# A change to a kernel

A Trainium2 kernel in raw Bass. Each change is traced through the code before it is run; then its result is given, and at the end why.

## The inputs

From the reference program:

~~~python
kernel_name = 'mk_seq_postln_d2_jaxref_r4_e4bc2f'
~~~

The reference program's inputs, by name, type and shape:

~~~text
L0_attn_x: float32 [4, 1024, 256]
L0_attn_Wq: float32 [256, 256]
L0_attn_Wk: float32 [256, 256]
L0_attn_Wv: float32 [256, 256]
L0_attn_Wo: float32 [256, 256]
L0_ffn_W_router: float32 [256, 8]
L0_ffn_b_router: float32 [8]
L0_ffn_W1: float32 [8, 256, 1024]
L0_ffn_b1: float32 [8, 1024]
L0_ffn_W2: float32 [8, 1024, 256]
L0_ffn_b2: float32 [8, 256]
L1_attn_Wk: float32 [256, 32]
L1_attn_Wv: float32 [256, 32]
L1_attn_Wq: float32 [8, 256, 32]
L1_attn_Wp: float32 [256, 256]
L1_attn_bp: float32 [256]
L1_ffn_w1_w: float32 [1024, 256]
L1_ffn_w1_s: float32 [1024]
L1_ffn_w2_w: float32 [1024, 256]
L1_ffn_w2_s: float32 [1024]
L1_ffn_h1_w: float32 [1024, 1024]
L1_ffn_h1_s: float32 [1024]
L1_ffn_h2_w: float32 [1024, 1024]
L1_ffn_h2_s: float32 [1024]
L1_ffn_w3_w: float32 [256, 1024]
L1_ffn_w3_s: float32 [256]
~~~

## The kernel

This version passes the check below. Parts that the changes do not touch are left out, as marked.

~~~python
from contextlib import ExitStack
import concourse.bass as bass
from concourse import mybir
from concourse.alu_op_type import AluOpType as ALU
F32 = mybir.dt.float32
F32R = mybir.dt.float32r
BF16 = mybir.dt.bfloat16
I32 = mybir.dt.int32
U32 = mybir.dt.uint32
ACT = mybir.ActivationFunctionType
X = mybir.AxisListType.X
P = 128
EPS = 1e-5
PRIMED = 1
# ... lines 15 to 24 stand in the diff
    link(engine.tensor_scalar(v, v, EPS, None, ALU.add))
    link(engine.tensor_scalar(shifted, v.bitcast(I32), 1, None, ALU.logical_shift_right))
    link(engine.tensor_scalar(y.bitcast(I32), shifted, -1, 0x5F3759DF, ALU.mult, ALU.add))
def rsqrt_newton(engine, link, y, v, t):
    for _ in range(RSQRT_STEPS):
        link(engine.tensor_tensor(t, y, v, ALU.mult))
        link(engine.tensor_tensor(t, t, y, ALU.mult))
        link(engine.tensor_scalar(t, t, -0.5, 1.5, ALU.mult, ALU.add))
        link(engine.tensor_tensor(y, t, y, ALU.mult))
def rsqrt(nc, link, y, v, t, shifted):
    rsqrt_guess(nc.vector, link, y, v, shifted)
    for _ in range(RSQRT_STEPS):
        link(nc.vector.scalar_tensor_tensor(t, y, -0.5, v, ALU.mult, ALU.mult))
        link(nc.vector.tensor_tensor(t, t, y, ALU.mult))
        link(nc.vector.scalar_tensor_tensor(y, t, 1.5, y, ALU.add, ALU.mult))
FFN_PIECE = 1024
def ffn_phase(nc, flag, x_in, ffn_weights, s_cols, s3_row, out, ident_dram, split):
    T, D = x_in.shape
# ... lines 43 to 45 left out
    CH = 512
    NT = CH // P
    PAIRS = T // CH // 2
    WDT = F32R if split else F32
    name = "f" if split else "g"
    with ExitStack() as ctx:
        def sb(n, s, d=F32):
            return ctx.enter_context(nc.sbuf_tensor(name + n, s, d))
        primed = []
        ctx.callback(nc.clear_and_free_semaphores, primed)
        def sem(n):
            primed.append(nc.alloc_semaphore(name + n))
            return primed[-1]
# ... lines 59 to 62 left out
        ident = sb("ident", [P, P])
# ... lines 64 to 67 left out
        xT = [sb(f"xT{q}", [P, KD, CH], WDT) for q in range(parts)]
# ... lines 69 to 83 left out
        const_in, w_in, half_done, xT_hi_done, xT_done, up_ps, t_ready, g_done, hi_done = (sem(n) for n in (
# ... lines 85 to 93 left out
        y_ps, y_used, z_done, st_done, mv_done, chain, o_ready = (sem(n) for n in (
# ... lines 95 to 99 left out
        to = [w.rearrange("p k n -> p (k n)")[:, q:q + FFN_PIECE] for w in (w[:] for w in weights)
              for q in range(0, w.shape[1] * w.shape[2], FFN_PIECE)]
        upto = [sum(w.shape[1] * w.shape[2] for w in weights[:n + 1]) // FFN_PIECE for n in range(len(weights))]
        if split:
            stage = sb("stage", [P, 2, FFN_PIECE])
# ... lines 105 to 107 left out
        block = ctx.enter_context(nc.Block())
# ... lines 109 to 122 left out
        def _(sp):
            with guarded(sp):
                for j in range(2):
                    sp.dma_start(x[:, j], chunk_dram(x_in, j)).then_inc(x_loaded[j], 16)
                    if j == 0:
                        sp.dma_start(ident[:], ident_dram).then_inc(const_in, 16)
                sp.dma_start(scl[:], s_cols).then_inc(const_in, 16)
                sp.dma_start(s3[:], s3_row).then_inc(const_in, 16)
                if not split:
                    for n, dst in enumerate(to):
                        sp.dma_start(dst, pieces[n]).then_inc(w_in, 16)
                else:
                    for n in range(len(to)):
                        if n >= 2:
                            sp.wait_ge(rounded, PRIMED + n - 1)
                        sp.dma_start(stage[:, n % 2], pieces[n]).then_inc(stage_in[n % 2], 16)
                def store(i, j):
                    c = 2 * i + j
                    sp.wait_ge(o_ready, PRIMED + NT * (c + 1))
                    sp.dma_start(chunk_dram(out, c), o[:, j]).then_inc(o_out[j], 16)
                with sp.Fori(0, PAIRS - 1) as i:
                    for j in range(2):
                        sp.wait_ge(z_done, PRIMED + NT * (2 * i + j + 1))
                        sp.dma_start(x[:, j], chunk_dram(x_in, 2 * i + j + 2)).then_inc(x_loaded[j], 16)
                        store(i, j)
                for j in range(2):
                    store(PAIRS - 1, j)
                for j in range(2):
                    sp.wait_ge(o_out[j], PRIMED + 16 * PAIRS)
        @block.tensor
        def _(pe):
# ... lines 154 to 225 left out
        if split:
            @block.gpsimd
            def _(pool):
                def chunk(i, j, first, last):
                    c = 2 * i + j
                    for m in range(KF):
                        pool.wait_ge(hi_done, PRIMED + KF * c + m + 1)
                        nc.gpsimd.tensor_tensor(ha[1][:, m], g[:, m % 2], ha[0][:, m], ALU.subtract).then_inc(h0_done, 1)
                with guarded(pool):
                    each_chunk(pool, chunk)
        @block.scalar
        def _(act):
# ... lines 238 to 286 left out
        def _(dve):
# ... lines 288 to 307 left out
            def chunk(i, j, first, last):
# ... lines 309 to 312 left out
                for m in range(KF):
                    p = m % 2
                    dve.wait_ge(t_ready, PRIMED + KF * c + m + 1)
                    nc.vector.scalar_tensor_tensor(a[:, p], t[:, p], 1.0, up[m % 3][0][:], ALU.add, ALU.mult).then_inc(a_done, 1)
                    dve.wait_ge(a_done, PRIMED + KF * c + m + 1)
                    if split:
# ... lines 319 to 322 left out
                        nc.vector.scalar_tensor_tensor(g[:, p], up[m % 3][1][:], half[:, 1, m:m + 1], a[:, p],
                                                       ALU.mult, ALU.mult).then_inc(g_done, 1)
# ... lines 325 to 327 left out
                    nc.vector.scalar_tensor_tensor(ha[0][:, m], up[m % 3][1][:], half[:, 1, m:m + 1], a[:, p],
                                                   ALU.mult, ALU.mult).then_inc(g_done, 1)
                for layer in range(2):
                    dst = (hb, ha)[layer]
                    for m in range(KF):
                        if split:
# ... lines 334 to 339 left out
                            nc.vector.tensor_tensor(dst[1][:, m], g[:, m % 2], dst[0][:, m],
                                                    ALU.subtract).then_inc(split_done[layer], 1)
# ... lines 342 to 345 left out
                for n in range(NT):
# ... lines 347 to 350 left out
                    nc.vector.tensor_tensor(z[:, n], psY[p], s3[:], ALU.mult).then_inc(y_used, 1)
                    dve.wait_ge(y_used, PRIMED + NT * c + n + 1)
                    nc.vector.tensor_tensor(z[:, n], z[:, n], x[:, j, n, :], ALU.add).then_inc(z_done, 1)
                    dve.wait_ge(z_done, PRIMED + NT * c + n + 1)
                    nc.vector.bn_stats(st[:, n], z[:, n]).then_inc(st_done, 1)
                    dve.wait_ge(half_done, PRIMED + 2)
                    dve.wait_ge(st_done, PRIMED + NT * c + n + 1)
                    nc.vector.bn_aggr(mv[:, n], st[:, n]).then_inc(mv_done, 1)
                if last:
                    normalise(c, j, i)
            with guarded(dve):
                dve.wait_ge(const_in, PRIMED + N_CONST)
                nc.vector.tensor_scalar(half[:, 0], scl[:, 0], 0.5, None, ALU.mult).then_inc(half_done, 1)
                dve.wait_ge(half_done, PRIMED + 1)
                nc.vector.tensor_tensor(half[:, 1], half[:, 0], scl[:, 1], ALU.mult).then_inc(half_done, 1)
# ... lines 366 to 372 stand in the diff
    NT = SEQ // P
    HALF = SEQ // 2
    E = w_router.shape[2]
    GROUP = 4
# ... lines 377 to 381 left out
    SCALE = float(D) ** -0.5
    with ExitStack() as ctx:
        def sb(n, s, d=F32):
            return ctx.enter_context(nc.sbuf_tensor("a" + n, s, d))
        def psum(n, s):
            return ctx.enter_context(nc.psum_tensor("a" + n, s, F32))
        primed = []
        ctx.callback(nc.clear_and_free_semaphores, primed)
        def sem(n):
            primed.append(nc.alloc_semaphore("a" + n))
# ... lines 392 to 397 stand in the diff
        raw = [sb(f"raw{n}", [P, KD, D]) for n in range(4)]
        score_hi, score_lo, value_hi, value_lo = (sb(n, [P, KD, D], F32R) for n in ("sc_hi", "sc_lo", "va_hi", "va_lo"))
        xs = sb("xs", [P, KD, SEQ])
        xT_hi, xT_lo, qT_hi, qT_lo = (sb(n, [P, KD, SEQ], F32R) for n in ("xT_hi", "xT_lo", "qT_hi", "qT_lo"))
# ... lines 402 to 406 left out
        shifted = sb("shifted", [P, NT], I32)
# ... lines 408 to 420 left out
        slot_i = [sb(f"slot_i{c}", [P, NT], I32) for c in range(2)]
        S = [psum(f"S{n}", [P, SEQ]) for n in range(2)]
        PT = psum("PT", [P, 2, GROUP, P])
        O = psum("O", [P, D])
        misc = psum("misc", [P, 512])
# ... lines 426 to 440 stand in the diff
        prime(nc, [s for s in primed if s not in by_gpsimd])
        block = ctx.enter_context(nc.Block())
        def wait_alone(eng, semaphore, value):
            eng.wait_ge(semaphore, value)
# ... lines 445 to 450 stand in the diff
            with eng.Fori(1, batches - 1) as b:
                attention(b, True, True)
            attention(batches - 1, True, False)
            tail(batches - 1)
        @block.sync
        def _(sp):
            for d, s in raws:
                sp.dma_start(d[:], s).then_inc(const_in, 16)
            for d, s in loads:
                sp.dma_start(d, s).then_inc(const_in, 16)
            sp.wait_ge(const_in, PRIMED + N_CONST)
            def attention(b, earlier, later):
                sp.wait_ge(x_lo, PRIMED + b)
                sp.dma_start(xs[:], xT_in[b]).then_inc(xs_in, 16)
                sp.wait_ge(z_done, PRIMED + NT * b)
                sp.dma_start(xin[:], tokens(x_in, b)).then_inc(xin_in, 16)
                if earlier:
                    tail(b - 1)
# ... lines 469 to 475 stand in the diff
            def tail(b):
                wait_alone(pool, slot_done, PRIMED + 2 * b + 2)
                for c in range(2):
                    for t in range(NT):
                        pool.indirect_dma_start(
                            out=slots, out_offset=bass.IndirectOffsetOnAxis(ap=slot_i[c][:, t:t + 1], axis=0),
# ... lines 482 to 487 stand in the diff
            def three(ps, left, right, first, last):
                (lh, ll), (rh, rl) = left, right
                nc.tensor.matmul(ps, lh, rh, start=first, stop=False)
# ... lines 491 to 493 left out
            for pair in range(2):
                if pair:
                    pe.wait_ge(ab_lo, PRIMED + 1)
                for m in range(KD):
                    for k in range(KD):
                        last = nc.tensor.matmul(misc[:, m * D:(m + 1) * D], raw[2 * pair][:, k, m * P:(m + 1) * P],
# ... lines 500 to 537 left out
            def transpose_rows(b, j):
                if j == 0:
                    pe.wait_ge(xn_done, PRIMED + b + 1)
                    pe.wait_ge(slot_done, PRIMED + 2 * b)
# ... lines 542 to 604 left out
        def _(act):
            for pair, hi in enumerate((score_hi, value_hi)):
                act.wait_ge(ab_ps, PRIMED + pair + 1)
                nc.scalar.activation(hi[:].rearrange("p k d -> p (k d)"), misc[:], ACT.Copy,
                                     scale=SCALE if pair == 0 else 1.0).then_inc(ab_hi, 1)
            def rows_out(b, j):
                act.wait_ge(t_ps, PRIMED + TRANSPOSES * b + j + 1)
                nc.scalar.activation(x1T[:, :, 2 * j * P:(2 * j + 2) * P], misc[:].rearrange("p (k t) -> p k t", k=KD),
                                     ACT.Copy).then_inc(t_ev, 1)
# ... lines 614 to 616 left out
            def x_high(b):
                act.wait_ge(xs_in, PRIMED + 16 * b + 16)
                act.wait_ge(s_ps, PRIMED + NT * b)
                nc.scalar.activation(xT_hi[:], xs[:], ACT.Copy).then_inc(x_hi, 1)
            def attention(b, earlier, later):
                for m in range(KD):
                    act.wait_ge(q_ps, PRIMED + 2 * b + m + 1)
                    nc.scalar.activation(qT_hi[:, m, :], S[m][:], ACT.Copy).then_inc(q_hi, 1)
                for half in range(2):
                    src = (PTf, S[0][:])[half]
                    act.wait_ge(v_ps, PRIMED + 2 * b + half + 1)
                    nc.scalar.activation(v_hi[:, half * NT // 2:(half + 1) * NT // 2, :].rearrange("p t d -> p (t d)"), src,
                                         ACT.Copy).then_inc(v_hi_done, 1)
# ... lines 630 to 637 left out
                for i in range(NT):
# ... lines 639 to 642 left out
                    for g, (n0, n1) in enumerate(groups[i]):
# ... lines 644 to 647 left out
                        nc.scalar.activation(pT_hi[:, g % 4, :n1 - n0, :], PT[:, g % 2, :n1 - n0, :],
                                             ACT.Copy).then_inc(pt_hi, 1)
# ... lines 650 to 652 left out
                    x_high(b + 1)
            def tail(b):
                for j in range(TRANSPOSES):
                    rows_out(b, j)
# ... lines 657 to 662 stand in the diff
            dve.wait_ge(const_in, PRIMED + N_CONST)
            nc.vector.tensor_copy(ident_bf[:], ident[:])
            nc.vector.tensor_copy(mask_bf[:], z[:, 0, :P])
            for pair, (hi, lo) in enumerate(((score_hi, score_lo), (value_hi, value_lo))):
                dve.wait_ge(ab_hi, PRIMED + pair + 1)
                nc.vector.scalar_tensor_tensor(lo[:].rearrange("p k d -> p (k d)"), misc[:], SCALE if pair == 0 else 1.0,
                                               hi[:].rearrange("p k d -> p (k d)"), ALU.mult, ALU.subtract).then_inc(ab_lo, 1)
            nc.vector.memset(cum[:, NT, :], 0.0).then_inc(chain, 1)
            def make_tail(b):
                n_link = [0]
                def link(ins, alone=False):
                    n_link[0] += 1
                    ins.then_inc(chain, 1)
                    (wait_alone if alone else lambda e, s, v: e.wait_ge(s, v))(dve, chain, PRIMED + LINKS * b + n_link[0] + 1)
                def choose():
# ... lines 678 to 686 left out
                    nc.vector.tensor_tensor(gap[:], top[:, :, 1], top[:, :, 0], ALU.subtract).then_inc(gap_done, 1)
# ... lines 688 to 691 left out
                    ins.then_inc(top_done, 1)
                    dve.wait_ge(top_done, PRIMED + b + 1)
                    nc.vector.tensor_tensor(both[:], oh[0][:], oh[1][:], ALU.add).then_inc(both_done, 1)
                def place():
# ... lines 696 to 708 left out
                    for c in range(2):
                        rank = route["rank"][c][:, bass.ds(b * NT, NT)]
                        keep = route["onehot"][c][:, bass.ds(b * NT, NT), :]
                        nc.vector.tensor_copy(keep, oh[c][:]).then_inc(chain, 1)
# ... lines 713 to 719 left out
                    link(nc.vector.tensor_copy(route["count"][:], cum[:, NT, :]))
# ... lines 721 to 729 left out
            def attention(b, earlier, later):
# ... lines 731 to 741 left out
                if earlier:
                    dve.wait_ge(x1_st, PRIMED + 16 * (b - 1))
                    dve.wait_ge(scattered, PRIMED + b - 1)
# ... lines 745 to 748 left out
                def residual(i):
                    dve.wait_ge(ex, PRIMED + NT * b + i + 1)
                    nc.vector.reciprocal(recip[:, i:i + 1], rowsum[:, i:i + 1]).then_inc(recip_done, 1)
# ... lines 752 to 755 left out
                    dve.wait_ge(recip_done, PRIMED + NT * b + i + 1)
                    nc.vector.scalar_tensor_tensor(z[:, i], O[:], recip[:, i:i + 1], xin[:, i], ALU.mult,
                                                   ALU.add).then_inc(z_done, 1)
                    dve.wait_ge(z_done, PRIMED + NT * b + i + 1)
                    nc.vector.bn_stats(st[:, i], z[:, i]).then_inc(st_done, 1)
                row_max(0)
                for i in range(NT):
                    if i + 1 < NT:
                        row_max(i + 1)
                    for g, (n0, n1) in enumerate(groups[i]):
                        g += first_group[i]
                        dve.wait_ge(pt_hi, PRIMED + NG * b + g + 1)
                        nc.vector.tensor_tensor(pT_lo[:, g % 4, :n1 - n0, :], PT[:, g % 2, :n1 - n0, :],
                                                pT_hi[:, g % 4, :n1 - n0, :], ALU.subtract).then_inc(pt_lo, 1)
# ... lines 770 to 778 left out
                wait_alone(dve, st_done, PRIMED + NT * b + NT)
                for i in range(NT):
                    ins = nc.vector.bn_aggr(mv[:, i], st[:, i])
                def link(ins):
                    n_link[0] += 1
                    ins.then_inc(mv_done, 1)
                    dve.wait_ge(mv_done, PRIMED + (2 + RSQRT_LINKS) * b + n_link[0])
# ... lines 786 to 789 left out
            def tail(b):
                dve.wait_ge(x1_st, PRIMED + 16 * b)
                dve.wait_ge(scattered, PRIMED + b)
                normalised()
                choose, place = make_tail(b)
                choose()
# ... lines 796 to 871 stand in the diff
    F = WN // (2 * KD)
    KF = F // P
    U = 256
    NH = U // P
    MAX_UNITS = most_tokens // U
    GROUP = 4
    MOST = results.shape[0] // U - 1
    with ExitStack() as ctx:
        def sb(n, s, d=F32):
            return ctx.enter_context(nc.sbuf_tensor("e" + n, s, d))
        def psum(n, s):
            return ctx.enter_context(nc.psum_tensor("e" + n, s, F32))
        primed = []
        ctx.callback(nc.clear_and_free_semaphores, primed)
        def sem(n):
# ... lines 887 to 895 stand in the diff
        xT_lo = sb("xT_lo", [P, KD, U], F32R)
        h = sb("h", [P, 4, U])
        h_hi = sb("h_hi", [P, KF, U], F32R)
        h_lo = sb("h_lo", [P, KF, U], F32R)
# ... lines 900 to 904 left out
        staged = sem("staged")
        bias_in = [sem(f"bias_in{b}") for b in range(2)]
        hi_done = sem("hi_done")
        lo_done = sem("lo_done")
# ... lines 909 to 915 left out
        h_done = sem("h_done")
        y_ps = sem("y_ps")
        y_done = sem("y_done")
        y_out = sem("y_out")
        unwatched = {n.engine: sem(f"unwatched{q}") for q, n in
                     enumerate((nc.sync, nc.gpsimd, nc.tensor, nc.scalar, nc.vector))}
        by_gpsimd = [staged, *bias_in]
        prime(nc, [s for s in primed if s not in by_gpsimd])
        block = ctx.enter_context(nc.Block())
        def w1(buf, k, m):
            return buf[:, k * F + m * P:k * F + (m + 1) * P]
        def w2(buf, k):
            return buf[:, KD * F + k * D:KD * F + (k + 1) * D]
        def wait_alone(eng, semaphore, value):
            eng.wait_ge(semaphore, value)
            eng.sem_inc(unwatched[eng.engine], 1)
        def for_units(eng, per_expert, per_unit):
            with eng.Fori(0, E // 2) as pair:
                for b in range(2):
                    e = 2 * pair + b
                    before = eng.value_load(units[0:1, bass.ds(e + 1, 1)], min_val=0, max_val=MOST)
                    upto = eng.value_load(units[0:1, bass.ds(e + 2, 1)], min_val=0, max_val=MOST)
                    per_expert(e, b, before, upto)
                    with eng.Fori(before, before + MAX_UNITS, GROUP) as g0:
                        with eng.If(g0 < upto):
                            with eng.Fori(g0, g0 + GROUP) as g:
                                with eng.If(g < upto):
                                    per_unit(e, b, g - before, g)
        @block.sync
        def _(sp):
            sp.dma_start(ident[:], ident_dram).then_inc(ident_in, 16)
            def per_unit(e, b, t, g):
                sp.wait_ge(xT_ps, PRIMED + g)
                row = nc.s_assert_within(e * capacity + t * U, 0, E * capacity - U, skip_runtime_bounds_check_because="g stays within the units counted")
                sp.dma_start(x[:], slots[bass.ds(row, U), :].rearrange("(n p) d -> p n d", p=P)).then_inc(x_in, 16)
            for_units(sp, lambda *_: None, per_unit)
            total = sp.value_load(units[0:1, E + 1:E + 2], min_val=0, max_val=MOST)
            sp.wait_ge(xT_ps, PRIMED + total)
            sp.dma_start(x[:], slots[0:U, :].rearrange("(n p) d -> p n d", p=P)).then_inc(x_in, 16)
# ... lines 955 to 975 stand in the diff
                for k in range(KD):
                    for n in range(NH):
# ... lines 978 to 984 stand in the diff
                    if m < 4:
                        pe.wait_ge(h_done, PRIMED + KF * g)
                    else:
                        pe.wait_ge(h_act, PRIMED + KF * g + m - 3)
                    for k in range(KD):
                        for n, (w, v) in enumerate(((w_hi, xT_hi), (w_hi, xT_lo), (w_lo, xT_hi))):
                            last = nc.tensor.matmul(psH[m % 4][:], w1(w[b], k, m), v[:, k, :], start=(k == 0 and n == 0),
                                                    stop=(k == KD - 1 and n == 2))
                    last.then_inc(h_ps, 1)
                pe.wait_ge(x_in, PRIMED + 16 * g + 32)
                transposes()
                pe.wait_ge(y_done, PRIMED + NH * g + 1)
                for n in range(NH):
                    for k in range(KF):
                        if n == 0:
                            pe.wait_ge(h_done, PRIMED + KF * g + k + 1)
                        for q, (v, w) in enumerate(((h_hi, w_hi), (h_lo, w_hi), (h_hi, w_lo))):
                            last = nc.tensor.matmul(psY[n][:], v[:, k, n * P:(n + 1) * P], w2(w[b], k),
                                                    start=(k == 0 and q == 0), stop=(k == KF - 1 and q == 2))
                last.then_inc(y_ps, 1)
            pe.wait_ge(ident_in, PRIMED + 16)
            pe.wait_ge(x_in, PRIMED + 16)
            transposes()
            for_units(pe, per_expert, per_unit)
        @block.scalar
        def _(act):
            def store(g):
                act.wait_ge(y_done, PRIMED + NH * g + 1)
                act.dma_start(results[bass.ds(nc.s_assert_within(g * U, 0, MOST * U, skip_runtime_bounds_check_because="g stays within the units counted"), U), :].rearrange("(n p) d -> p n d", p=P), y[:]).then_inc(y_out, 16)
            def per_expert(e, b, before, upto):
                wait_alone(act, bias_in[b], 8 * (e - b) + 16)
            def per_unit(e, b, t, g):
                for m in range(KF):
                    act.wait_ge(h_ps, PRIMED + KF * g + m + 1)
                    if m >= 4:
                        act.wait_ge(h_done, PRIMED + KF * g + m - 3)
                    nc.scalar.activation(h[:, m % 4], psH[m % 4][:], ACT.Relu, bias=bias[:, b, m:m + 1]).then_inc(h_act, 1)
                    if m == 3:
                        store(g)
            for_units(act, per_expert, per_unit)
            total = act.value_load(units[0:1, E + 1:E + 2], min_val=0, max_val=MOST)
            store(total)
            wait_alone(act, y_out, PRIMED + 16 * total + 16)
        @block.vector
        def _(dve):
            def transposed(g):
                dve.wait_ge(xT_ps, PRIMED + g + 1)
                nc.vector.tensor_copy(xT_hi[:], psT[:]).then_inc(xT_hi_done, 1)
                dve.wait_ge(xT_hi_done, PRIMED + g + 1)
                nc.vector.tensor_tensor(xT_lo[:], psT[:], xT_hi[:], ALU.subtract).then_inc(xT_done, 1)
            def per_expert(e, b, before, upto):
                wait_alone(dve, bias_in[b], 8 * (e - b) + 16)
            def per_unit(e, b, t, g):
                for m in range(KF):
                    dve.wait_ge(h_act, PRIMED + KF * g + m + 1)
                    nc.vector.tensor_copy(h_hi[:, m], h[:, m % 4]).then_inc(h_hi_done, 1)
                    dve.wait_ge(h_hi_done, PRIMED + KF * g + m + 1)
                    nc.vector.tensor_tensor(h_lo[:, m], h[:, m % 4], h_hi[:, m], ALU.subtract).then_inc(h_done, 1)
                transposed(g + 1)
                dve.wait_ge(y_ps, PRIMED + g + 1)
                dve.wait_ge(y_out, PRIMED + 16 * g + 16)
                for n in range(NH):
                    nc.vector.tensor_tensor(y[:, n], psY[n][:], bias[:, b, KF:], ALU.add).then_inc(y_done, 1)
            nc.vector.memset(y[:], 0.0).then_inc(y_done, 1)
            dve.wait_ge(ident_in, PRIMED + 16)
            transposed(0)
            for_units(dve, per_expert, per_unit)
def heads_phase(nc, x1_in, results, route, wkv3, wq, wp, bp_row, ident_dram, mask_dram, maskT_dram, x3_out,
                batches, ffn_weights, flag):
    T, D = x1_in.shape
# ... lines 1055 to 1066 left out
    with ExitStack() as ctx:
        def sb(n, s, d=F32):
            return ctx.enter_context(nc.sbuf_tensor("m" + n, s, d))
        def psum(n, s):
            return ctx.enter_context(nc.psum_tensor("m" + n, s, F32))
        primed = []
        ctx.callback(nc.clear_and_free_semaphores, primed)
        def sem(n):
            primed.append(nc.alloc_semaphore("m" + n))
            return primed[-1]
        ident, ident_bf, mask_bf, maskT_bf = (sb(n, [P, P], d) for n, d in (
# ... lines 1078 to 1085 left out
        x1 = sb("x1", [P, NT, D])
# ... lines 1087 to 1122 left out
        (const_in, setup, x1_ld, rows_ready, x2_done, res_done, t_ps, t_hi, t_lo, kv_ps, kv_sb, k_hi, k_lo, v_ps,
         v_done, q_ps, q_hi, q_lo, s_ps, mx, nm_ps, nm_hi, nm_lo, st_ps, ex, pv_ps, o_used, att_done, pr_ps, z_done, chain,
         x3_done, x3_st, st_done, stA_done, check_hi, compared, miss_done, total_ps, flag_done) = (sem(n) for n in names)
# ... lines 1126 to 1129 left out
        unwatched = {n.engine: sem(f"unwatched{q}") for q, n in
                     enumerate((nc.sync, nc.gpsimd, nc.tensor, nc.scalar, nc.vector))}
        loads = [(ident[:], ident_dram), (z[:, 0, :P], mask_dram), (z[:, 1, :P], maskT_dram), (wkv_raw[:], wkv3), (wq_raw[:], wq), (wp_sb[:], wp), (bp[:], bp_row)]
# ... lines 1133 to 1138 left out
        SCORES_AT = {0: (0, 1), 1: (2,), 2: (3,), 3: (4,), 4: (5,), 5: (6,), 6: (7,)}
        MAX_AT = 8
        ROWS_AT = {0: 0, 1: 1}
        Q_AT = {4: 0, 6: 1}
        PIECE = SEQ // 4
        assert HEADS == 8 and NT == 8
        by_gpsimd = [*y_in, *nm_in, *q_in]
        prime(nc, [s for s in primed if s not in by_gpsimd])
        block = ctx.enter_context(nc.Block())
        def wait_alone(eng, semaphore, value):
            eng.wait_ge(semaphore, value)
            eng.sem_inc(unwatched[eng.engine], 1)
        def tokens(ap, b):
            return ap.rearrange("(b t p) d -> b p t d", t=NT, p=P)[b]
        def each_sequence(eng, body):
            body(0, False, True)
            with eng.Fori(1, batches - 1) as b:
                body(b, True, True)
            body(batches - 1, True, False)
        def of_head(b, h):
            return HEADS_IN[h % QB] * b + h // QB + 1
        @block.sync
        def _(sp):
            sp.dma_start(x1[:], tokens(x1_in, 0)).then_inc(x1_ld, 16)
            for d, s in loads:
                sp.dma_start(d, s).then_inc(const_in, 16)
            def store(b):
                sp.wait_ge(x3_done, PRIMED + b + 1)
                sp.dma_start(tokens(x3_out, b), out_row[:]).then_inc(x3_st, 16)
            def sequence(b, earlier, more):
                if more:
                    sp.wait_ge(x2_done, PRIMED + b + 1)
                    sp.dma_start(x1[:], tokens(x1_in, b + 1)).then_inc(x1_ld, 16)
                for h in range(HEADS):
                    n = HEADS * b + h
                    if earlier or h >= 2:
                        sp.wait_ge(compared, PRIMED + n - 1)
                    sp.dma_start(checked[:, h % 2], ffn_weights[:, bass.ds(n * CHECK, CHECK)]).then_inc(check_in[h % 2], 16)
                    if earlier and h == 3:
                        store(b - 1)
            each_sequence(sp, sequence)
            store(batches - 1)
            sp.wait_ge(x3_st, PRIMED + 16 * batches)
        @block.gpsimd
        def _(pool):
# ... lines 1184 to 1234 left out
        def _(pe):
# ... lines 1236 to 1360 left out
        def _(act):
# ... lines 1362 to 1417 left out
        def _(dve):
# ... lines 1419 to 1516 left out
            def sequence(b, earlier, more):
# ... lines 1518 to 1578 left out
                for i in range(NT):
# ... lines 1580 to 1582 left out
                    nc.vector.tensor_tensor(z[:, i], S[i % 2][:, :D], res[:, i], ALU.add).then_inc(z_done, 1)
                    dve.wait_ge(z_done, PRIMED + NT * b + i + 1)
                    nc.vector.bn_stats(st[:, i], z[:, i]).then_inc(st_done, 1)
                if not more:
                    dve.wait_ge(st_done, PRIMED + NT * batches)
# ... lines 1588 to 1591 left out
            LINKS = 4 + 2 * NT + 8 + 2 * (2 + RSQRT_LINKS)
            each_sequence(dve, sequence)
            dve.wait_ge(total_ps, PRIMED + 1)
            nc.vector.tensor_scalar(flag[0:1, 0:1], ST[0][:1, :1], 0.0, None, ALU.is_gt).then_inc(flag_done, 1)
            dve.wait_ge(flag_done, PRIMED + 1)
def model_program(nc, t, out):
    T, D = t["x"].shape
    batches = t["xT"].shape[0]
    experts = t["expert_weights"].shape[0]
    tiles = T // P
    capacity = T + UNIT
    most_units = (2 * T) // UNIT + experts - 1
    x1, x3 = (nc.dram_tensor(n, [T, D], F32, kind="Internal").ap() for n in ("x1_dram", "x3_dram"))
    slots = nc.dram_tensor("slots_dram", [experts * capacity, D], F32, kind="Internal").ap()
    results = nc.dram_tensor("results_dram", [(most_units + 1) * UNIT, D], F32, kind="Internal").ap()
    with ExitStack() as ctx:
        def sb(n, s, d=F32):
            return ctx.enter_context(nc.sbuf_tensor(n, s, d))
        weights_inexact = sb("weights_inexact", [1, 1], I32)
        with ExitStack() as routing:
            def rsb(n, s, d=F32):
                return routing.enter_context(nc.sbuf_tensor(n, s, d))
# ... lines 1614 to 1629 stand in the diff
            ffn_phase(nc, weights_inexact, x3, t["ffn_weights"], t["ffn_scales"], t["w3_scales"], out,
                      t["ident"], split)
def kernel(**inputs):
    import numpy as np
# ... lines 1634 to 1637 left out
    B, S, D = a["L0_attn_x"].shape
    E, _, F = a["L0_ffn_W1"].shape
    def rows(w):
        return w.reshape(-1, P, *w.shape[1:]).swapaxes(0, 1)
# ... lines 1642 to 1677 left out
~~~

## The check

Each version is built for the chip and then run in the instruction-level simulator with its race detector on. The run must end, and the outputs must be finite and agree with the reference within bounds. A version can fail by a data race, a semaphore race, a deadlock, NaN or inf, wrong values, a read of memory that it has not written, or a refusal by the build. The simulator fills memory that was never written with NaN and refuses most reads of bytes that still belong to an earlier tile.

## Change 1, to the kernel above

~~~diff
--- before.py
+++ after.py
@@ -15,10 +15,15 @@
 UNIT = 256
 def prime(nc, semaphores):
     with nc.Block() as block:
-        @block.gpsimd
-        def _(pool):
-            for semaphore in semaphores:
-                pool.sem_inc(semaphore, PRIMED)
+        def share(n):
+            def raise_by_one(eng):
+                for semaphore in semaphores[n::4]:
+                    eng.sem_inc(semaphore, PRIMED)
+            return raise_by_one
+        block.gpsimd(share(0))
+        block.sync(share(1))
+        block.scalar(share(2))
+        block.vector(share(3))
 RSQRT_STEPS = 3
 RSQRT_LINKS = 3 + 3 * RSQRT_STEPS
 def rsqrt_guess(engine, link, y, v, shifted):
@@ -366,7 +371,7 @@
                 dve.wait_ge(half_done, PRIMED + 2)
                 each_chunk(dve, chunk)
 def attend_and_route_phase(nc, x_in, xT_in, wqT, wkT, wvT, wo, w_router, b_router, consts, route, x1_out, slots,
-                           batches, capacity):
+                           batches, capacity, units, starts_dram, results, first_expert, expert_weights):
     T, D = x_in.shape
     KD = D // P
     SEQ = T // batches
@@ -392,6 +397,15 @@
             return primed[-1]
         ident, ident_bf, mask_bf, before_me, all_ones = (sb(n, [P, P], d) for n, d in (
             ("ident", F32), ("ident_bf", BF16), ("mask_bf", BF16), ("before_me", F32), ("all_ones", F32)))
+        starts = sb("starts", [P, T // UNIT])
+        begun = sb("begun", [P, E, T // UNIT])
+        taken = sb("taken", [P, E])
+        before = sb("before", [P, E + 2])
+        first_row = sb("first_row", [P, E])
+        count_i = sb("count_i", [1, E], I32)
+        zeros = sb("zeros", [P, UNIT // P, D])
+        by_expert = sb("by_expert", [P, T // P, E])
+        row_f = sb("row_f", [P, T // P])
         iota_e = sb("iota_e", [P, E])
         br = sb("br", [P, E])
         wr = sb("wr", [P, KD, E])
@@ -426,15 +440,18 @@
         PTf = PT[:].rearrange("p a b c -> p (a b c)")
         names = ("const_in xs_in xin_in ab_ps ab_hi ab_lo x_hi x_lo q_ps q_hi q_lo v_ps v_hi v_lo s_ps mx ex pt_ps pt_hi "
                  "pt_lo o_ps z_done chain ln_chain xn_done t_ps t_ev lg_ps both_done px_ps gap_done e_done slot_done sc_out scattered x1_st "
-                 "st_done recip_done top_done mv_done").split()
+                 "st_done recip_done top_done mv_done zeros_done counted zeros_out "
+                 "unreached_out step first_in first_hi first_lo").split()
         (const_in, xs_in, xin_in, ab_ps, ab_hi, ab_lo, x_hi, x_lo, q_ps, q_hi, q_lo, v_ps, v_hi_done, v_lo_done, s_ps, mx,
          ex, pt_ps, pt_hi, pt_lo, o_ps, z_done, chain, ln_chain, xn_done, t_ps, t_ev, lg_ps, both_done, px_ps, gap_done, e_done,
-         slot_done, sc_out, scattered, x1_st, st_done, recip_done, top_done, mv_done) = (sem(n) for n in names)
+         slot_done, sc_out, scattered, x1_st, st_done, recip_done, top_done, mv_done, zeros_done, counted,
+         zeros_out, unreached_out, step, first_in, first_hi, first_lo) = (sem(n) for n in names)
         unwatched = {n.engine: sem(f"unwatched{q}") for q, n in
                      enumerate((nc.sync, nc.gpsimd, nc.tensor, nc.scalar, nc.vector))}
         loads = [(ident[:], consts["ident"]), (z[:, 0, :P], consts["mask"]),
                  (before_me[:], consts["before_me"]), (all_ones[:], consts["all_ones"]), (iota_e[:], consts["iota_e"]),
-                 (br[:], b_router), (wr[:], w_router)]
+                 (br[:], b_router), (wr[:], w_router),
+                 (starts[:], starts_dram)]
         raws = list(zip(raw, (wqT, wkT, wvT, wo)))
         N_CONST = 16 * (len(loads) + len(raws))
         by_gpsimd = [sc_out]
@@ -445,6 +462,7 @@
             eng.sem_inc(unwatched[eng.engine], 1)
         def tokens(ap, b):
             return ap.rearrange("(b t p) d -> b p t d", t=NT, p=P)[b]
+        SURE_UNITS = 2 * T // UNIT
         TRANSPOSES = NT // 2
         def each_sequence(eng, attention, tail):
             attention(0, False, True)
@@ -469,7 +487,19 @@
             def tail(b):
                 sp.wait_ge(xn_done, PRIMED + b + 1)
                 sp.dma_start(tokens(x1_out, b), xn[:]).then_inc(x1_st, 16)
+            sp.wait_ge(zeros_done, PRIMED + 1)
+            for n in range(SURE_UNITS + 1, results.shape[0] // UNIT):
+                sp.dma_start(results[n * UNIT:(n + 1) * UNIT, :].rearrange("(n p) d -> p n d", p=P), zeros[:]
+                             ).then_inc(unreached_out, 16)
+            sp.dma_start(first_expert[0][:], expert_weights[0]).then_inc(first_in, 16)
             each_sequence(sp, attention, tail)
+            sp.wait_ge(counted, PRIMED + 1)
+            for e in range(E):
+                n = sp.value_load(count_i[0:1, e:e + 1], min_val=0, max_val=T)
+                sp.dma_start(slots[bass.ds(e * capacity + n, UNIT), :].rearrange("(n p) d -> p n d", p=P), zeros[:]
+                             ).then_inc(zeros_out, 16)
+            sp.wait_ge(zeros_out, PRIMED + 16 * E)
+            sp.wait_ge(unreached_out, PRIMED + 16 * (results.shape[0] // UNIT - SURE_UNITS - 1))
             sp.wait_ge(x1_st, PRIMED + 16 * batches)
         @block.gpsimd
         def _(pool):
@@ -482,6 +512,7 @@
                             in_=xn[:, t, :], in_offset=None).then_inc(sc_out, 16)
                 pool.wait_ge(sc_out, 16 * 2 * NT * (b + 1))
                 pool.sem_inc(scattered, 1)
+            nc.gpsimd.memset(zeros[:], 0.0).then_inc(zeros_done, 1)
             each_sequence(pool, lambda b, earlier, later: tail(b - 1) if earlier else None, tail)
         @block.tensor
         def _(pe):
@@ -657,6 +688,8 @@
                 weights(b)
             x_high(0)
             each_sequence(act, attention, tail)
+            act.wait_ge(first_in, PRIMED + 16)
+            nc.scalar.activation(first_expert[1][:], first_expert[0][:], ACT.Copy).then_inc(first_hi, 1)
         @block.vector
         def _(dve):
             LINKS = 1 + 1 + 1 + 1 + 2 + 1 + NT + 1 + 2 * 4 + 1
@@ -796,76 +829,31 @@
                 place()
             x_low(0)
             each_sequence(dve, attention, tail)
-def plan_phase(nc, route, units, starts_dram, slots, results, capacity, unit):
-    E = route["count"].shape[1]
-    D = slots.shape[1]
-    TILES = route["rank"][0].shape[1]
-    STARTS = starts_dram.shape[1]
-    with ExitStack() as ctx:
-        def sb(n, s, d=F32):
-            return ctx.enter_context(nc.sbuf_tensor("p" + n, s, d))
-        def sem(n):
-            return ctx.enter_context(nc.semaphore("p" + n))
-        starts = sb("starts", [P, STARTS])
-        begun = sb("begun", [P, E, STARTS])
-        taken = sb("taken", [P, E])
-        before = sb("before", [P, E + 2])
-        first_row = sb("first_row", [P, E])
-        count_i = sb("count_i", [1, E], I32)
-        zeros = sb("zeros", [P, unit // P, D])
-        by_expert = sb("by_expert", [P, TILES, E])
-        row_f = sb("row_f", [P, TILES])
-        starts_in, zeros_done, counted, zeros_out, unreached_out, step = (sem(n) for n in ("starts_in", "zeros_done", "counted",
-                                                                            "zeros_out",
-                                                                                           "unreached_out", "step"))
-        prime(nc, [])
-        block = ctx.enter_context(nc.Block())
-        @block.sync
-        def _(sp):
-            sp.dma_start(starts[:], starts_dram).then_inc(starts_in, 16)
-            sp.wait_ge(counted, 1)
-            sp.wait_ge(zeros_done, 1)
-            for e in range(E):
-                n = sp.value_load(count_i[0:1, e:e + 1], min_val=0, max_val=TILES * P)
-                sp.dma_start(slots[bass.ds(e * capacity + n, unit), :].rearrange("(n p) d -> p n d", p=P), zeros[:]
-                             ).then_inc(zeros_out, 16)
-            sp.wait_ge(zeros_out, 16 * E)
-        sure_units = 2 * TILES * P // unit
-        most_units = results.shape[0] // unit - 1
-        @block.scalar
-        def _(act):
-            act.wait_ge(zeros_done, 1)
-            for n in range(sure_units + 1, most_units + 1):
-                act.dma_start(results[n * unit:(n + 1) * unit, :].rearrange("(n p) d -> p n d", p=P), zeros[:]
-                              ).then_inc(unreached_out, 16)
-            act.wait_ge(unreached_out, 16 * (most_units - sure_units))
-        @block.gpsimd
-        def _(pool):
-            nc.gpsimd.memset(zeros[:], 0.0).then_inc(zeros_done, 1)
-        @block.vector
-        def _(dve):
             steps = [0]
             def then(ins):
                 steps[0] += 1
                 ins.then_inc(step, 1)
-                dve.wait_ge(step, steps[0])
+                dve.wait_ge(step, PRIMED + steps[0])
+            dve.wait_ge(chain, PRIMED + LINKS * batches + 1)
             nc.vector.tensor_copy(count_i[:], route["count"][0:1, :]).then_inc(counted, 1)
-            dve.wait_ge(starts_in, 16)
-            then(nc.vector.tensor_tensor(begun[:], route["count"][:].unsqueeze(2).to_broadcast([P, E, STARTS]),
-                                         starts[:].unsqueeze(1).to_broadcast([P, E, STARTS]), ALU.is_gt))
+            then(nc.vector.tensor_tensor(begun[:], route["count"][:].unsqueeze(2).to_broadcast([P, E, T // UNIT]),
+                                         starts[:].unsqueeze(1).to_broadcast([P, E, T // UNIT]), ALU.is_gt))
             then(nc.vector.tensor_reduce(taken[:], begun[:], X, ALU.add))
             then(nc.vector.memset(before[:], 0.0))
             for e in range(E):
                 then(nc.vector.tensor_tensor(before[:, e + 2:e + 3], before[:, e + 1:e + 2], taken[:, e:e + 1], ALU.add))
             then(nc.vector.tensor_copy(units[:], before[0:1, :]))
-            then(nc.vector.tensor_scalar(first_row[:], before[:, 1:E + 1], float(unit), float(unit), ALU.mult, ALU.add))
+            then(nc.vector.tensor_scalar(first_row[:], before[:, 1:E + 1], float(UNIT), float(UNIT), ALU.mult, ALU.add))
             for c in range(2):
                 then(nc.vector.tensor_tensor(by_expert[:], route["onehot"][c][:],
-                                             first_row[:].unsqueeze(1).to_broadcast([P, TILES, E]), ALU.mult))
+                                             first_row[:].unsqueeze(1).to_broadcast([P, T // P, E]), ALU.mult))
                 then(nc.vector.tensor_reduce(row_f[:], by_expert[:], X, ALU.add))
                 then(nc.vector.tensor_tensor(row_f[:], row_f[:], route["rank"][c][:], ALU.add))
                 then(nc.vector.tensor_copy(route["row"][c][:], row_f[:]))
-def moe_phase(nc, units, slots, w_pack, b_pack, results, ident_dram, capacity, most_tokens):
+            dve.wait_ge(first_hi, PRIMED + 1)
+            nc.vector.tensor_tensor(first_expert[2][:], first_expert[0][:], first_expert[1][:],
+                                    ALU.subtract).then_inc(first_lo, 1)
+def moe_phase(nc, units, first_expert, slots, w_pack, b_pack, results, ident_dram, capacity, most_tokens):
     D = slots.shape[1]
     KD = D // P
     E, _, WN = w_pack.shape
@@ -887,9 +875,9 @@
             primed.append(nc.alloc_semaphore("e" + n))
             return primed[-1]
         ident = sb("ident", [P, P])
-        stage = sb("stage", [P, WN])
-        w_hi = [sb(f"w_hi{b}", [P, WN], F32R) for b in range(2)]
-        w_lo = [sb(f"w_lo{b}", [P, WN], F32R) for b in range(2)]
+        stage = first_expert[0]
+        w_hi = [first_expert[1], sb("w_hi1", [P, WN], F32R)]
+        w_lo = [first_expert[2], sb("w_lo1", [P, WN], F32R)]
         bias = sb("bias", [P, 2, KF + D])
         x = sb("x", [P, NH, D])
         xT_hi = sb("xT_hi", [P, KD, U], F32R)
@@ -955,21 +943,25 @@
             wait_alone(sp, x_in, PRIMED + 16 * total + 16)
         @block.gpsimd
         def _(pool):
-            pool.dma_start(stage[:], w_pack[0]).then_inc(staged, 16)
-            with pool.Fori(0, E // 2) as pair:
+            pool.dma_start(bias[:, 0], b_pack[0]).then_inc(bias_in[0], 16)
+            pool.dma_start(stage[:], w_pack[1]).then_inc(staged, 16)
+            def prepare(e, b):
+                pool.dma_start(bias[:, b], b_pack[e]).then_inc(bias_in[b], 16)
+                wait_alone(pool, staged, 16 * e)
+                nc.gpsimd.tensor_copy(w_hi[b][:], stage[:]).then_inc(hi_done, 1)
+                pool.wait_ge(hi_done, PRIMED + e)
+                nc.gpsimd.tensor_tensor(w_lo[b][:], stage[:], w_hi[b][:], ALU.subtract).then_inc(lo_done, 1)
+                pool.wait_ge(lo_done, PRIMED + e)
+                pool.dma_start(stage[:], w_pack[(e + 1) % E]).then_inc(staged, 16)
+            prepare(1, 1)
+            with pool.Fori(1, E // 2) as pair:
                 for b in range(2):
                     e = 2 * pair + b
                     held = pool.value_load(units[0:1, bass.ds(e, 1)], min_val=0, max_val=MOST)
                     wait_alone(pool, y_ps, PRIMED + held)
                     pool.wait_ge(y_done, PRIMED + NH * held + 1)
-                    pool.dma_start(bias[:, b], b_pack[e]).then_inc(bias_in[b], 16)
-                    wait_alone(pool, staged, 16 * (e + 1))
-                    nc.gpsimd.tensor_copy(w_hi[b][:], stage[:]).then_inc(hi_done, 1)
-                    pool.wait_ge(hi_done, PRIMED + e + 1)
-                    nc.gpsimd.tensor_tensor(w_lo[b][:], stage[:], w_hi[b][:], ALU.subtract).then_inc(lo_done, 1)
-                    pool.wait_ge(lo_done, PRIMED + e + 1)
-                    pool.dma_start(stage[:], w_pack[(e + 1) % E]).then_inc(staged, 16)
-            pool.wait_ge(staged, 16 * (E + 1))
+                    prepare(e, b)
+            pool.wait_ge(staged, 16 * E)
         @block.tensor
         def _(pe):
             def transposes():
@@ -978,7 +970,7 @@
                         last = nc.tensor.transpose(psT[:, k, n * P:(n + 1) * P], x[:, n, k * P:(k + 1) * P], ident[:])
                 last.then_inc(xT_ps, 1)
             def per_expert(e, b, before, upto):
-                wait_alone(pe, lo_done, PRIMED + e + 1)
+                wait_alone(pe, lo_done, PRIMED + e)
             def per_unit(e, b, t, g):
                 pe.wait_ge(xT_done, PRIMED + g + 1)
                 for m in range(KF):
@@ -1614,16 +1606,21 @@
             units = rsb("units", [1, experts + 2], I32)
             route = dict(weight=[rsb(f"weight{c}", [P, tiles]) for c in range(2)],
                          row=[rsb(f"row{c}", [P, tiles], I32) for c in range(2)])
-            with ExitStack() as counting:
-                def csb(n, s):
-                    return counting.enter_context(nc.sbuf_tensor(n, s, F32))
-                route.update(rank=[csb(f"rank{c}", [P, tiles]) for c in range(2)],
-                             onehot=[csb(f"onehot{c}", [P, tiles, experts]) for c in range(2)],
-                             count=csb("count", [P, experts]))
-                attend_and_route_phase(nc, t["x"], t["xT"], t["wqT"], t["wkT"], t["wvT"], t["wo"], t["w_router"],
-                                       t["b_router"], t, route, x1, slots, batches, capacity)
-                plan_phase(nc, route, units, t["unit_starts"], slots, results, capacity, UNIT)
-            moe_phase(nc, units, slots, t["expert_weights"], t["expert_biases"], results, t["ident"], capacity, T)
+            with ExitStack() as first:
+                columns = t["expert_weights"].shape[2]
+                first_expert = [first.enter_context(nc.sbuf_tensor(f"first_expert{n}", [P, columns], d))
+                                for n, d in enumerate((F32, F32R, F32R))]
+                with ExitStack() as counting:
+                    def csb(n, s):
+                        return counting.enter_context(nc.sbuf_tensor(n, s, F32))
+                    route.update(rank=[csb(f"rank{c}", [P, tiles]) for c in range(2)],
+                                 onehot=[csb(f"onehot{c}", [P, tiles, experts]) for c in range(2)],
+                                 count=csb("count", [P, experts]))
+                    attend_and_route_phase(nc, t["x"], t["xT"], t["wqT"], t["wkT"], t["wvT"], t["wo"], t["w_router"],
+                                           t["b_router"], t, route, x1, slots, batches, capacity, units, t["unit_starts"],
+                                           results, first_expert, t["expert_weights"])
+                moe_phase(nc, units, first_expert, slots, t["expert_weights"], t["expert_biases"], results, t["ident"],
+                          capacity, T)
             heads_phase(nc, x1, results, route, t["wkv"], t["wq"], t["wp"], t["bp"], t["ident"], t["mask"], t["maskT"], x3,
                         batches, t["ffn_weights"], weights_inexact)
         for split in (True, False):
~~~

### Trace

1. The hunks in order.
 - `prime`: primed semaphores are dealt to gpsimd, sync, scalar and vector by `semaphores[n::4]`.
 - Attention signature and buffers: nine SBUF tensors from the plan phase, under prefix "a".
 - Semaphores: eight new names, and `starts` joins `loads`.
 - SP: zero stores to `results` and `slots`, and a load of `first_expert[0]`.
 - Pool: memset of `zeros`. ACT: copy into `first_expert[1]`.
 - DVE: plan arithmetic after the tails, then the subtract into `first_expert[2]`. `plan_phase` is removed.
 - MoE: `stage`, `w_hi[0]`, `w_lo[0]` become the `first_expert` tensors; the pool loop starts at pair 1; PE waits `PRIMED + e`.
 - `model_program`: scopes nested to match.

2. `prime`. With 10 semaphores, share 0 takes 0, 4, 8; share 1 takes 1, 5, 9; share 2 takes 2, 6; share 3 takes 3, 7. Each is raised once. Could a phase wait run before another engine's raise? The primes sit in their own `nc.Block()`, and the working block opens after it. The earlier form had the same cross-engine need: Pool raised semaphores that SP, PE, ACT and DVE waited on. The block's end carries that order for every engine, so the split adds no new kind of dependence.

3. Name lists. The string gains zeros_done, counted, zeros_out, unreached_out, step, first_in, first_hi, first_lo; the tuple gains the same eight in that order. None is in `by_gpsimd`, so all start at 1. Every new wait adds `PRIMED`: `zeros_done` 1+1, `counted` 1+1, `first_in` 1+16, `first_hi` 1+1, `step` `PRIMED + steps[0]`. `N_CONST` comes from `len(loads)`, so the eighth load is counted, and DVE waits on it before anything reads `starts`.

4. SP stores of zeros. The `results` loop runs n from `SURE_UNITS + 1` to `results.shape[0] // UNIT - 1`, which is (rows/UNIT − SURE_UNITS − 1) transfers; the wait asks for 16 times that plus 1. It matches. `zeros` is written by the Pool memset, which precedes every Pool wait, so SP's wait on `zeros_done` cannot stall a cycle. The `slots` loop issues E transfers and waits `16 * E` plus 1.

5. Can the `slots` zeros collide with the scatter? Formerly a block boundary separated them. Now SP waits only `counted`, which DVE raises after its last tail. Pool's last tail waits `slot_done`, issues the indirect DMAs and waits `sc_out`, and SP never waits on `scattered`. The last batch's scatters may therefore be in flight with the zero stores. Addresses decide: the zeros take rows `e * capacity + n` to 255 past that, with n the final count of expert e. A scatter row is by design `e * capacity` plus a rank, which lies below the count; the slot formula's own lines are left out. Since capacity is T + UNIT, n + UNIT ≤ capacity even at n = T, so the zeros do not enter the next expert's rows. The byte sets are disjoint. The Trainium skill says different DMAs are not ordered, but no shared byte needs an order. A detector marking all of `slots` as written by an indirect DMA would also object to the scatters one tail issues back to back before its single `sc_out` wait; this remains the widest uncertainty.

6. The plan arithmetic on DVE. `dve.wait_ge(chain, PRIMED + LINKS * batches + 1)`: the `cum` memset adds 1, each batch adds LINKS. Batch 1's first link waits `PRIMED + LINKS + 2`, right after its own increment, so batch 0 must supply LINKS; the total is reachable and covers the `count`, `rank` and `onehot` writes on that chain. `count_i` is then copied and raises `counted`; each dependent operation goes through `then`. First steps wait 2, 3, 4, each after its own increment. `begun` needs `starts_dram` to be T // UNIT wide; its construction is left out. `sure_units` was 2·TILES·P/unit and is now 2T/UNIT, the same.

7. First expert. SP loads `first_expert[0]`; ACT waits 17 on `first_in` and writes `first_expert[1]`; DVE waits 2 on `first_hi`, so its read of `[0]` is ordered behind the load through ACT. Nobody waits `first_lo`. Is the last write complete before PE reads `w_lo[0]`? The block ends first, followed by the prime block. The passing MoE's final `transposed` likewise leaves `xT_lo` with no waiter before its memory is released. That boundary orders the write. ACT's Copy to F32R and DVE's F32R subtract are legal SBUF operations.

8. MoE counts with E = 8.
 - Start: bias 0 sets `bias_in[0]` = 16; `w_pack[1]` sets `staged` = 16.
 - `prepare(1, 1)`: waits `staged` 16, `hi_done` 2, `lo_done` 2, then loads `w_pack[2]`.
 - e = 2: `held` is `units[2]`, the end of expert 0; it waits `y_ps` and `y_done`, so buffer 0 and bias 0 are free. `bias_in[0]` = 32, `staged` 32, `lo_done` 3.
 - e = 7: `staged` 112, `lo_done` 8, then loads `w_pack[0]`, `staged` 128.
 - Final wait: 16·8 = 128, met.
 PE at e = 0 waits 1, already true, and its weights are in place; at e = 1 it waits 2, at e = 7 it waits 8. ACT and DVE wait `8 * (e - b) + 16`: 16, 16, 32, up to 64. All match.

9. Refill of `stage`. `w_pack[1]` overwrites `first_expert[0]` while its old readers, ACT and DVE, were in the previous block. Later refills follow `lo_done`. This closes.

10. Space and lifetime. `first_expert` is three tensors of WN columns, now live during attention. Several attention tensors are left out, so the total cannot be formed. In MoE the same three replace three of its own, so that phase does not grow. `counting` closes before MoE, which uses only `units`; `heads_phase` gets `row` and `weight` from the outer scope.

11. Weighing. Counts, primed offsets and lifetimes agree. The riskiest new access is the zero store to `slots` beside the last scatters; it is closed by `bass.ds(e * capacity + n, UNIT)`, which starts at the final count. Residual doubts are the detector's handling of indirect writes and the unseen SBUF total. The forecast is a pass.

Verdict before the run: it passes the check (chance of passing: 77 in 100).

### Result

The version failed with a semaphore race.

~~~text
SemaphoreRace: SP (I-3043) increments semaphore 104:ehi_done from 0 to 1 but is not ordered after Pool (I-3032), which cleared it: on hardware the increment may land before that and be discarded.
~~~

## Trying a fix

The message says SP's raise of semaphore 104, `ehi_done`, from 0 to 1 is not ordered after Pool's clear. The prefix "e" places it in `moe_phase`: `prime` gave the raise to SP through `block.sync(share(1))`. The earlier phase ends with `nc.clear_and_free_semaphores`, whose clear ran on Pool, and a freed number is handed out again. With all raises on Pool, its own program order put clear before raise. Dealing them to sync, scalar and vector removed that; the block's end orders only what follows. A repair must put a block boundary between clear and raise. The removed `prime(nc, [])` shows the form: a block with an empty Pool body. Inside `prime` it covers every phase and keeps the raises shared.

~~~diff
--- before.py
+++ after.py
@@ -15,4 +15,8 @@
 UNIT = 256
 def prime(nc, semaphores):
+    with nc.Block() as block:
+        @block.gpsimd
+        def _(pool):
+            pass
     with nc.Block() as block:
         def share(n):
~~~

Pool reaches the end of the empty block after its clear, and SP, ACT and DVE leave that block before their shares begin, so every raise follows the clear in all phases. No count or space changes. The remaining risks are that an empty block gives no boundary, though the passing kernel used one before the plan phase, and a later fault in the MoE phase that this failure hid. Its counts for `staged`, `lo_done` and `bias_in` hold. Chance of passing: 83 in 100.

The patched version passed the check.

The run bears out the cause: with a block boundary before the raises, the version passes the check. It was not run on a chip. The patch cures the fault and keeps the raises shared among four engines. The sentence "A repair must put a block boundary between clear and raise" says too much: the raise has only to be ordered after the clear, and leaving the raises on Pool, or a wait that follows the clear, would also do that. "Inside `prime` it covers every phase" rests partly on a guess: `ffn_phase`'s call, likely in left-out lines, is not printed. No other printed line needs mending.

## Why change 1 failed

The rule that decides the case comes from the message: an increment that is not ordered after the clear of its semaphore may be discarded. The Trainium skill's architecture overview supports it: engines run their own instruction streams and synchronise only through semaphores.

A chip would be harmed if the increment were lost, as the message says of hardware: `hi_done` would lack its base of 1, and in `prepare(1, 1)` `pool.wait_ge(hi_done, PRIMED + e)` asks for 2 and would see 1, a hang. That outcome on a chip is not run.

The trace in hindsight. Step 2 went wrong. It says "The block's end carries that order for every engine, so the split adds no new kind of dependence." It checked only the far side of the increments, raise before wait, and took the near side, clear before raise, for granted.

The printed code pointed there: `ctx.callback(nc.clear_and_free_semaphores, primed)` in every phase but `plan_phase`, and the priming confined to Pool. The removed `plan_phase` called `prime(nc, [])`, a block that raised nothing, before SP's load made the first increment of `starts_in`. Together they suggest that a recycled semaphore must first be raised by the engine that cleared it, or by another engine only where something, such as the end of a later block, orders the raise after the clear. The patched version does the latter.

Step 11 then ranked the `slots` stores as the riskiest access and never returned to `prime`. Those stores, doubted in steps 5 and 11, remain in the patched version, which passed. The recounted MoE values in step 8 (`staged` 16 to 128, `bias_in` up to 64, `lo_done` 8) hold for the E = 8 it assumed.

To carry over. When a change moves the first increment of a cleared and reallocated semaphore to another engine, find which engine clears it and what orders that increment after the clear. An ordering of the increment before later waits does not supply that.
